# A change to a kernel

A Trainium2 kernel in raw Bass. Each change is traced through the code before it is run; then its result is given, and at the end why.

## The inputs

From the reference program:

~~~python
kernel_name = 'mk_seq_preln_d4_jaxref_r8_82fd76'
~~~

The reference program's inputs, by name, type and shape:

~~~text
L0_attn_x: float32 [2, 1024, 256]
L0_attn_Wq: float32 [256, 256]
L0_attn_bq: float32 [256]
L0_attn_Wk: float32 [256, 256]
L0_attn_bk: float32 [256]
L0_attn_Wv: float32 [256, 256]
L0_attn_bv: float32 [256]
L0_attn_Wo: float32 [256, 256]
L0_attn_bo: float32 [256]
L0_ffn_in_gamma: float32 [256]
L0_ffn_in_beta: float32 [256]
L0_ffn_agg_w: float32 [256, 256]
L0_ffn_agg_b: float32 [256]
L0_ffn_pn_gamma: float32 [256]
L0_ffn_pn_beta: float32 [256]
L0_ffn_d1_w: float32 [256, 1024]
L0_ffn_d1_b: float32 [1024]
L0_ffn_d2_w: float32 [1024, 256]
L0_ffn_d2_b: float32 [256]
L0_ffn_bc_w: float32 [256, 256]
L0_ffn_bc_b: float32 [256]
L0_ffn_gate_w: float32 [256, 256]
L0_ffn_gate_b: float32 [256]
L0_ffn_out_gamma: float32 [256]
L0_ffn_out_beta: float32 [256]
L1_attn_Wq: bfloat16 [4, 256, 256]
L1_attn_bq: bfloat16 [4, 256]
L1_attn_Wk: bfloat16 [4, 256, 256]
L1_attn_bk: bfloat16 [4, 256]
L1_attn_Wv: bfloat16 [4, 256, 256]
L1_attn_bv: bfloat16 [4, 256]
L1_attn_Wo: bfloat16 [4, 256, 256]
L1_attn_bo: bfloat16 [4, 256]
L1_ffn_w_norm: float32 [256]
L1_ffn_w_router: float32 [256, 32]
L1_ffn_w_gate: float32 [32, 256, 176]
L1_ffn_w_up: float32 [32, 256, 176]
L1_ffn_w_down: float32 [32, 176, 256]
L1_ffn_sw_gate: float32 [256, 704]
L1_ffn_sw_up: float32 [256, 704]
L1_ffn_sw_down: float32 [704, 256]
L1_ffn_w_shared_gate: float32 [256, 1]
L2_attn_ln_w: float32 [256]
L2_attn_ln_b: float32 [256]
L2_attn_in_proj_w: float32 [1288, 256]
L2_attn_dt_bias: float32 [8]
L2_attn_A_log: float32 [8]
L2_attn_Dp: float32 [8]
L2_attn_norm_w: float32 [512]
L2_attn_out_proj_w: float32 [256, 512]
L2_attn_fc1_w: float32 [1024, 256]
L2_attn_fc1_b: float32 [1024]
L2_attn_fc2_w: float32 [256, 1024]
L2_attn_fc2_b: float32 [256]
L2_ffn_gate_w: float32 [8, 256]
L2_ffn_expert_gate: float32 [8, 176, 256]
L2_ffn_expert_up: float32 [8, 176, 256]
L2_ffn_expert_down: float32 [8, 256, 176]
L2_ffn_shared_gate: float32 [352, 256]
L2_ffn_shared_up: float32 [352, 256]
L2_ffn_shared_down: float32 [256, 352]
L3_attn_w_qkvz: float32 [8192, 256]
L3_attn_w_ba: float32 [64, 256]
L3_attn_conv_w: float32 [6144, 1, 4]
L3_attn_A_log: float32 [32]
L3_attn_dt_bias: float32 [32]
L3_attn_norm_weight: float32 [64]
L3_attn_w_out: float32 [256, 2048]
L3_ffn_w_gate_up: float32 [2048, 256]
L3_ffn_w_proj: float32 [256, 1024]
~~~

## The kernel

This version passes the check below. Parts that the changes do not touch are left out, as marked.

~~~python
import numpy as np
from contextlib import ExitStack
import concourse.bass as bass
from concourse import mybir
FIRST_STAGE, LAST_STAGE = 0, 7
F32 = mybir.dt.float32
BF16 = mybir.dt.bfloat16
I32 = mybir.dt.int32
U32 = mybir.dt.uint32
ALU = mybir.AluOpType
ACT = mybir.ActivationFunctionType
AX = mybir.AxisListType
P = 128
B, S, H = 2, 1024, 256
T = B * S
NT = T // P
KC = H // P
# ... lines 18 to 21 left out
        sb = lambda name, shape, dt=F32: es.enter_context(nc.sbuf_tensor(name, shape, dt))
# ... lines 23 to 34 left out
        self.core, self.nc, self.tag, self.es, self.sems = core, core.nc, tag, ExitStack(), []
# ... lines 36 to 44 left out
    def sb(self, name, shape, dt=F32):
        return self.es.enter_context(self.nc.sbuf_tensor(f"{self.tag}_{name}", shape, dt))
    def sem(self, name):
        self.sems.append(self.nc.alloc_semaphore(f"{self.tag}_{name}"))
        return self.sems[-1]
# ... lines 50 to 57 left out
        block = ph.block()
        piece = lambda i: range(i * NT // PIECES, (i + 1) * NT // PIECES)
        @block.sync
        def _(sp):
            for i in range(PIECES):
                t0, t1 = piece(i).start, piece(i).stop
                sp.dma_start(core.x[:, t0:t1, :], core.dram["x"][:, t0:t1, :]).then_inc(loaded[i], 16)
        @block.vector
        def _(dve):
            for i in range(PIECES):
                dve.wait_ge(loaded[i], 16)
                for t in piece(i):
                    measure(core, dve, t)
        @block.gpsimd
        def _(pool):
            pool.memset(core.ident[:], 0.0).then_inc(filled, 1)
            pool.memset(core.ones[:], 1.0)
            for i, v in enumerate((1e-5, 1e-6, float(np.finfo(np.float32).eps), 1.0)):
                pool.memset(core.eps[:, i:i + 1], v)
            pool.wait_ge(filled, 1)
            pool.affine_select(out=core.ident[:], in_=core.ident[:], compare_op=ALU.not_equal, fill=1.0,
                               base=0, pattern=[[-1, P]], channel_multiplier=1).then_inc(shaped, 1)
            pool.wait_ge(shaped, 1)
# ... lines 81 to 87 left out
        h_ready, turned, copied = ph.sem("h"), ph.sem("turned"), ph.sem("copied")
        block = ph.block()
        @block.vector
        def _(dve):
            for t in range(NT):
                dve.bn_aggr(mv[:, t, :], core.stats[:, t, :]).then_inc(mv_ready, 1)
            dve.wait_ge(std_ready, 1)
            dve.reciprocal(rstd[:], std[:]).then_inc(rstd_ready, 1)
            dve.wait_ge(rstd_ready, 1)
            for t in range(NT):
                dve.tensor_scalar(core.h[:, t, :], core.x[:, t, :], mv[:, t, 0:1], rstd[:, t:t + 1],
                                  ALU.subtract, ALU.mult).then_inc(h_ready, 1)
        @block.scalar
        def _(act):
            act.wait_ge(mv_ready, NT)
            act.activation(std[:], mv[:, :, 1], ACT.Sqrt, bias=core.eps[:, 0:1]).then_inc(std_ready, 1)
            for u in range(NT // 2):
                act.wait_ge(turned, u + 1)
                act.activation(core.hT[:, :, u * 2 * P:(u + 1) * 2 * P],
                               core.ps[:, u % 4, :].rearrange("p (k n) -> p k n", k=KC), ACT.Copy).then_inc(copied, 1)
        @block.tensor
        def _(pe):
            for u in range(NT // 2):
                if u >= 4:
                    pe.wait_ge(copied, u - 3)
                pe.wait_ge(h_ready, 2 * u + 2)
                for k in range(KC):
                    for j in range(2):
                        c = k * 2 * P + j * P
                        last = pe.transpose(core.ps[:, u % 4, c:c + P], core.h[:, 2 * u + j, k * P:(k + 1) * P],
                                            core.ident[:])
                last.then_inc(turned, 1)
# ... lines 120 to 124 left out
def attention0(core):
    nc, ps, hT, dram = core.nc, core.ps, core.hT, core.dram
    with Phase(core, "a0") as ph:
        wqk = ph.sb("wqk", [P, HF0, KC, 4, P])
        wv, bv = ph.sb("wv", [P, KC, H]), ph.sb("bv", [P, H])
# ... lines 130 to 152 left out
        block = ph.block()
# ... lines 154 to 196 left out
        def _(sp):
            sp.dma_start(wqk[:, 0], dram["a0_wqk"][:, 0]).then_inc(wload0, 16)
            for dst, name in ((bqk, "a0_bqk"), (cos, "a0_cos"), (sin, "a0_sin"), (par, "a0_par")):
                sp.dma_start(dst[:], dram[name]).then_inc(const, 16)
            sp.dma_start(wqk[:, 1], dram["a0_wqk"][:, 1]).then_inc(wload1, 16)
            sp.dma_start(wv[:], dram["a0_wv"]).then_inc(wvload, 16)
            for dst, name in ((bv, "a0_bv"), (gather, "a0_gather"), (spread, "a0_spread"), (pick, "a0_pick"), (wo, "a0_wo")):
                sp.dma_start(dst[:], dram[name]).then_inc(const2, 16)
        @block.gpsimd
        def _(pool):
# ... lines 207 to 215 left out
            pool.affine_select(out=causalT[:], in_=causalT[:], compare_op=ALU.is_ge, fill=-1.0e30, base=0,
                               pattern=[[1, P]], channel_multiplier=-1).then_inc(idb, 1)
# ... lines 218 to 408 left out
        def _(dve):
# ... lines 410 to 464 left out
            def turned(u):
# ... lines 466 to 540 left out
    def __init__(self, eng, sem, base=0):
        self.eng, self.sem, self.base, self.n = eng, sem, base, 0
# ... lines 543 to 549 left out
def thought0(core):
    nc, ps, hT, dram = core.nc, core.ps, core.hT, core.dram
    with Phase(core, "f0") as ph:
# ... lines 553 to 570 left out
        block = ph.block()
        HALF = NT // B
# ... lines 573 to 576 left out
        over = lambda v: v.unsqueeze(1).broadcast_to([P, KC, B])
        @block.sync
        def _(sp):
            for dst, name in ((cols, "f0_cols"), (agg, "f0_agg"), (gate_w, "f0_gate_w")):
                sp.dma_start(dst[:], dram[name]).then_inc(load_first, 16)
            for dst, name in ((d1, "f0_d1"), (d2, "f0_d2"), (bc, "f0_bc"), (bc_b, "f0_bc_b"), (gate_b, "f0_row_gate_b"), (out_g, "f0_row_g"), (out_b, "f0_row_b")):
                src = dram[name]
                if name.startswith("f0_row"):
                    src = src.broadcast_to([P, H])
                sp.dma_start(dst[:], src).then_inc(load, 16)
# ... lines 587 to 744 left out
        def _(pool):
            pool.wait_ge(load, 16 * 7)
            for n in range(NT):
                pool.tensor_tensor(core.x[:, n, :], core.x[:, n, :], out_b[:], ALU.add)
            for n in range(NT):
                pool.wait_ge(gated, n + 1)
                pool.tensor_tensor(gate[:, n, :], gate[:, n, :], gate_b[:], ALU.add).then_inc(biased, 1)
            pool.wait_ge(bc_ready, 1)
            own = Chain(pool, pool_own)
            for b in range(B):
                for n in range(b * HALF, b * HALF + ON_POOL):
                    pool.wait_ge(sig, n // 4 + 1)
                    own.link(pool.tensor_tensor(o[:, n, :], gate[:, n, :], bcast[:, b, :], ALU.mult))
                    pool.tensor_tensor(o[:, n, :], o[:, n, :], core.h[:, n, :], ALU.add).then_inc(o_ready, 1)
# ... lines 759 to 774 left out
def attention1(core):
    nc, ps, hT, dram = core.nc, core.ps, core.hT, core.dram
    with Phase(core, "a1") as ph:
# ... lines 778 to 792 left out
        block = ph.block()
# ... lines 794 to 798 left out
        def _(sp):
            sp.dma_start(b16[:, 0:LAYERS1], dram["a1_b"]).then_inc(load0, 16)
            sp.dma_start(w16[:, 0], dram["a1_w"][:, 0]).then_inc(load0, 16)
            sp.dma_start(w16[:, 1:LAYERS1], dram["a1_w"][:, 1:]).then_inc(load, 16)
            ternary.transfers(sp)
# ... lines 804 to 935 left out
        def _(dve):
# ... lines 937 to 944 left out
            def layer(l, s):
# ... lines 946 to 960 left out
                for n in range(NT):
                    top, neg, row = nmax[:, n % 2:n % 2 + 1], nbias[:, n % 2:n % 2 + 1], rowc[:, n:n + 1]
# ... lines 963 to 1001 left out
SC = len(SM)
EG = 4
DROPPED = float(1 << 20)
def experts1(core):
    nc = core.nc
    with Phase(core, "m1") as outer:
        wv = outer.sb("wv", [P, TOP1, NT])
        gidx = outer.sb("gidx", [P, TOP1, NT], I32)
        rows_in = nc.dram_tensor("m1_rows_in", [E1 * CAP1, H], F32).ap()
        rows_out = nc.dram_tensor("m1_rows_out", [E1 * CAP1, H], F32).ap()
        sgu, sd = outer.sb("sgu", [P, KC, 2, FS1]), outer.sb("sd", [P, SC, H])
        sgate = outer.sb("sgate", [P, NT])
        wgu, wd = outer.sb("wgu", [P, 2, EG, KC, 2 * F1]), outer.sb("wd", [FH1, 2, EG, 2, H])
# ... lines 1015 to 1045 left out
def route1(core, rows_in, wv, gidx, sgu, sd, sgate, wgu, wd):
    nc, ps, hT, dram, x1 = core.nc, core.ps, core.hT, core.dram, core.h
    with Phase(core, "r1") as ph:
        wn, wr = ph.sb("wn", [P, H]), ph.sb("wr", [P, KC, E1 + 1])
        before, base = ph.sb("before", [P, P]), ph.sb("base", [P, E1])
        four_t, zero = ph.sb("four_t", [P, NT]), ph.sb("zero", [P, 2048])
# ... lines 1052 to 1063 left out
        silu, hid = ph.sb("silu", [P, 3, BANK]), ph.sb("hid", [P, 2, SC, BANK])
# ... lines 1065 to 1069 left out
        block = ph.block()
        NTB = T // BANK
        HALF = NT // 2
# ... lines 1073 to 1075 left out
        def _(sp):
            sp.dma_start(wn[:], dram["m1_wn"].broadcast_to([P, H])).then_inc(load, 16)
            for dst, name in ((wr, "m1_wr"), (sgu, "m1_sgu"), (sd, "m1_sd")):
                sp.dma_start(dst[:], dram[name]).then_inc(load, 16)
            sp.wait_ge(zeroed, 1)
            for i in range(4):
                sp.dma_start(rows_in.rearrange("(p r) n -> p (r n)", p=P)[:, i * 2048:(i + 1) * 2048],
                             zero[:]).then_inc(zero_put, 16)
            for g in range(2):
                sp.dma_start(wgu[:, g], dram["m1_wgu"][g].rearrange("p e k n -> p (e k n)")).then_inc(groups, 16)
                sp.dma_start(wd[:, g], dram["m1_wd"][g].rearrange("p e k n -> p (e k n)")).then_inc(groups, 16)
            sp.wait_ge(groups, 16 * 4)
        @block.gpsimd
        def _(pool):
# ... lines 1090 to 1092 left out
            pool.iota(base[:], pattern=[[CAP1, E1]], base=0, channel_multiplier=0,
                      allow_small_or_imprecise_dtypes=True).then_inc(consts, 1)
            pool.iota(four_t[:], pattern=[[TOP1, NT]], base=0, channel_multiplier=0,
                      allow_small_or_imprecise_dtypes=True).then_inc(consts, 1)
            pool.wait_ge(consts, 4)
            pool.affine_select(out=before[:], in_=before[:], compare_op=ALU.is_gt, fill=0.0, base=0,
                               pattern=[[1, P]], channel_multiplier=-1).then_inc(consts, 1)
# ... lines 1100 to 1103 left out
            for r in range(TOP1):
                pool.wait_ge(routed, r + 1)
                for t in range(NT):
                    pool.indirect_dma_start(out=rows_in, out_offset=bass.IndirectOffsetOnAxis(ap=sidx[:, r, t:t + 1], axis=0),
                                            in_=x1[:, t, :], in_offset=None, bounds_check=E1 * CAP1 - 1,
                                            oob_is_err=False).then_inc(scattered, 16)
# ... lines 1110 to 1227 left out
def expert_rows1(core, rows_in, rows_out, wgu, wd):
    nc, ps, dram = core.nc, core.ps, core.dram
    with Phase(core, "e1") as ph:
        xe, xeT = ph.sb("xe", [P, 2, EG, H]), ph.sb("xeT", [P, EG, KC, P])
        silu, hid = ph.sb("silu", [FH1, EG, 2, P]), ph.sb("hid", [FH1, EG, 2, P])
# ... lines 1233 to 1235 left out
        turned, xT_ready, gu, silu_ready, hid_ready, down, y_ready = (
            ph.sem(n) for n in ("turned", "xT", "gu", "silu", "hid", "down", "y"))
        block = ph.block()
        NG = E1 // EG
        xin = rows_in.rearrange("(g e p) n -> g p e n", e=EG, p=P)
        yout = rows_out.rearrange("(g e p) n -> g p e n", e=EG, p=P)
        @block.sync
        def _(sp):
            def one(ap, g, dims):
                return ap[bass.ds(g, 1)].rearrange(f"o p {dims} -> (o p) {dims}")
            for s in range(2):
                sp.dma_start(xe[:, s], one(xin, s, "e n")).then_inc(loaded[s], 16)
            with sp.Fori(1, NG // 2) as i:
                for s in range(2):
                    g = 2 * i + s
                    sp.wait_ge(down, g - 1)
                    sp.dma_start(wgu[:, s], one(dram["m1_wgu"], g, "e k n")).then_inc(loaded[s], 16)
                    sp.dma_start(wd[:, s], one(dram["m1_wd"], g, "e k n")).then_inc(loaded[s], 16)
                    sp.dma_start(xe[:, s], one(xin, g, "e n")).then_inc(loaded[s], 16)
# ... lines 1255 to 1303 left out
        def _(dve):
            with dve.Fori(0, NG // 2) as i:
                for s in range(2):
                    n = 2 * i + s
                    for b in range(2):
                        dve.wait_ge(turned, 2 * n + b + 1)
                        dve.tensor_copy(xeT[:, 2 * b:2 * b + 2].rearrange("p e k n -> p (e k n)"), ps[:, b, :]).then_inc(xT_ready, 1)
                    for e in range(EG):
                        dve.wait_ge(silu_ready, EG * n + e + 1)
                        dve.tensor_tensor(hid[:, e, :, :], ps[0:FH1, 2 + e, 2 * P:4 * P].rearrange("p (q n) -> p q n", q=2),
                                          silu[:, e, :, :], ALU.mult).then_inc(hid_ready, 1)
def combine1(core, rows_out, wv, gidx, sgu, sd, sgate):
    nc, ps = core.nc, core.ps
    RING = 8
    with Phase(core, "c1") as ph:
        row = ph.sb("row", [P, RING, H])
        silu, hid = ph.sb("silu", [P, 3, BANK]), ph.sb("hid", [P, 2, SC, BANK])
        fetched = [ph.sem(f"fetched{i}") for i in range(RING)]
        added, gu, silu_ready, hid_ready, down, x_added = (ph.sem(n) for n in ("added", "gu", "silu", "hid", "down", "x_added"))
        block = ph.block()
# ... lines 1324 to 1326 left out
        def _(pool):
            for n in range(NT * TOP1):
                t, r = n // TOP1, n % TOP1
                if n >= RING:
                    pool.wait_ge(added, n - RING + 1)
                pool.indirect_dma_start(out=row[:, n % RING, :], out_offset=None, in_=rows_out,
                                        in_offset=bass.IndirectOffsetOnAxis(ap=gidx[:, r, t:t + 1], axis=0),
                                        bounds_check=E1 * CAP1 - 1, oob_is_err=False).then_inc(fetched[n % RING], 16)
        @block.tensor
        def _(pe):
            shared_rows(pe, core, blocks, sgu, sd, hid, gu, hid_ready, down, x_added)
        @block.scalar
        def _(act):
            shared_silu(act, core, silu, gu, hid_ready, silu_ready)
        @block.vector
        def _(dve):
            def add_rows(t):
                for r in range(TOP1):
                    n = t * TOP1 + r
                    dve.wait_ge(fetched[n % RING], 16 * (n // RING + 1))
# ... lines 1347 to 1354 left out
            for b, tb in enumerate(blocks):
# ... lines 1356 to 1361 left out
                for j in range(4):
                    t = 4 * tb + j
                    dve.wait_ge(down, 2 * b + j // 2 + 1)
# ... lines 1365 to 1371 left out
def layout_experts1(a):
    g = lambda n: a["L1_ffn_" + n]
    gate, up = (g(n).reshape(E1 // EG, EG, KC, P, F1).transpose(0, 3, 1, 2, 4) for n in ("w_gate", "w_up"))
    sd = np.zeros((P, SC, H), np.float32)
# ... lines 1376 to 1391 left out
def affine_norm2(core):
    nc, ps, dram, h = core.nc, core.ps, core.dram, core.h
    with Phase(core, "n2") as ph:
# ... lines 1395 to 1397 left out
        load, stat, aggr, std_ready, own_dve, x_h, h_ready, turned, copied = (
            ph.sem(n) for n in ("load", "stat", "aggr", "std", "own_dve", "x_h", "h", "turned", "copied"))
        block = ph.block()
        @block.sync
        def _(sp):
            sp.dma_start(w[:], dram["s2_ln_w"]).then_inc(load, 16)
            sp.dma_start(b[:], dram["s2_ln_b"]).then_inc(load, 16)
        @block.gpsimd
        def _(pool):
            for t in range(NT):
                pool.tensor_tensor(core.x[:, t, :], core.x[:, t, :], h[:, t, :], ALU.add).then_inc(x_h, 1)
        @block.vector
        def _(dve):
            own = Chain(dve, own_dve)
            for t in range(NT):
                dve.bn_stats(stats[:, t, :], h[:, t, :]).then_inc(stat, 1)
            for t in range(NT):
                dve.wait_ge(stat, t + 1)
                dve.bn_aggr(mv[:, t, :], stats[:, t, :]).then_inc(aggr, 1)
            dve.wait_ge(std_ready, 1)
            own.link(dve.reciprocal(rstd[:], std[:]))
            for t in range(NT):
                dve.wait_ge(x_h, t + 1)
                dve.tensor_scalar(h[:, t, :], h[:, t, :], mv[:, t, 0:1], rstd[:, t:t + 1], ALU.subtract,
                                  ALU.mult).then_inc(h_ready, 1)
        @block.scalar
        def _(act):
            act.wait_ge(aggr, NT)
            act.activation(std[:], mv[:, :, 1], ACT.Sqrt, bias=core.eps[:, 0:1]).then_inc(std_ready, 1)
            act.wait_ge(load, 32)
            for u in range(NT // 2):
                act.wait_ge(turned, u + 1)
                for k in range(KC):
                    last = act.activation(core.hT[:, k, u * 2 * P:(u + 1) * 2 * P], ps[:, u % 4, k * 2 * P:(k + 1) * 2 * P], ACT.Identity,
                                          bias=b[:, k:k + 1], scale=w[:, k:k + 1])
                last.then_inc(copied, 1)
        @block.tensor
        def _(pe):
            for u in range(NT // 2):
                if u >= 4:
                    pe.wait_ge(copied, u - 3)
                pe.wait_ge(h_ready, 2 * u + 2)
                for k in range(KC):
                    for j in range(2):
                        c = k * 2 * P + j * P
                        last = pe.transpose(ps[:, u % 4, c:c + P], h[:, 2 * u + j, k * P:(k + 1) * P], core.ident[:])
                last.then_inc(turned, 1)
def scan_mlp2(core):
    nc, ps, hT, dram = core.nc, core.ps, core.hT, core.dram
    with Phase(core, "c2") as ph:
# ... lines 1448 to 1456 left out
        upto, after = ph.sb("upto", [P, P]), ph.sb("after", [P, P])
# ... lines 1458 to 1467 left out
        hid = core.h[:].rearrange("p t n -> p (t n)").rearrange("p (a m n) -> p a m n", a=2, m=MC2)
        (load_tok, load, load_mlp, const, tokp, tok_r, dt_e, dt_r, dA_r, bcp, bc_r, gp, g_r, own_dve, seg_in, segp,
         dec_e, cbp, m_r, x_r, xp_r, intra, interp, upd, inter_r, st_r, y_r, y2_r, ss_r, sd_r, na_r,
         ring_p, evicted, out_p, x_added, biased, op_r) = (ph.sem(n) for n in (
# ... lines 1472 to 1474 left out
        block = ph.block()
        SEG, CB, RING, INTRA, INTER, UPD, OUT = 0, 1, (2, 3), 4, 5, 6, 7
        order = [b * NQ + c for c in range(NQ) for b in range(B)]
# ... lines 1478 to 1494 left out
        def _(sp):
            sp.dma_start(wtok[:], dram["s2_wtok"]).then_inc(load_tok, 16)
            sp.dma_start(dtb[:], dram["s2_dtb"].broadcast_to([P, NH2])).then_inc(load_tok, 16)
            for dst, name in ((wbc, "s2_wbc"), (wz, "s2_wz")):
                sp.dma_start(dst[:], dram[name]).then_inc(load, 16)
            for dst, name, n in ((na, "s2_alog", NH2), (dp, "s2_dp", NH2)):
                sp.dma_start(dst[:], dram[name].broadcast_to([P, n])).then_inc(load, 16)
            sp.dma_start(b2[:], dram["s2_b2"].broadcast_to([P, H])).then_inc(load_mlp, 16)
            for dst, name in ((f1, "s2_f1"), (b1, "s2_b1"), (op, "s2_op"), (nw, "s2_nw"), (f2, "s2_f2")):
                sp.dma_start(dst[:], dram[name]).then_inc(load_mlp, 16)
        @block.gpsimd
        def _(pool):
# ... lines 1507 to 1513 left out
            pool.affine_select(out=upto[:], in_=upto[:], compare_op=ALU.is_ge, fill=0.0, base=0,
                               pattern=[[1, P]], channel_multiplier=-1).then_inc(const, 1)
            pool.affine_select(out=after[:], in_=after[:], compare_op=ALU.is_gt, fill=0.0, base=0,
                               pattern=[[-1, P]], channel_multiplier=1).then_inc(const, 1)
            pool.affine_select(out=notyet[:], in_=notyet[:], compare_op=ALU.is_ge, fill=-1.0e30, base=0,
                               pattern=[[0, 4], [1, P]], channel_multiplier=-1).then_inc(const, 1)
# ... lines 1520 to 1527 left out
            for n, t in enumerate(order):
                s = n % 2
                if n >= 2:
                    pool.wait_ge(y_r, n - 1)
# ... lines 1532 to 1541 left out
        def _(pe):
# ... lines 1543 to 1620 left out
            def within(n):
                s = n % 2
                pe.wait_ge(m_r, 2 * n + 2)
                if n >= 1:
                    pe.wait_ge(y_r, n)
# ... lines 1626 to 1690 left out
        def _(act):
# ... lines 1692 to 1724 left out
            def turn_copy(n):
# ... lines 1726 to 1728 left out
                act.activation(yT[:, n % 3, :], ps[:, bank("turn", n), :], ACT.Copy).then_inc(evicted, 1)
# ... lines 1730 to 1737 left out
            for t in range(NT):
                act.wait_ge(tokp, t + 1)
                act.activation(tok[:, t, :], ps[:, t % 4, 0:2 * P], ACT.Copy).then_inc(tok_r, 1)
# ... lines 1741 to 1776 left out
        def _(dve):
# ... lines 1778 to 1837 left out
            for i in range(NT + 2):
# ... lines 1839 to 1858 left out
                if i < NT:
# ... lines 1860 to 1866 left out
                    dve.tensor_tensor(y[:, s, :], ps[:, INTRA, :], inter[:, s, :], ALU.add).then_inc(y_r, 1)
                    dve.wait_ge(y_r, n + 1)
# ... lines 1869 to 1877 left out
def layout_mixer2(a):
# ... lines 1879 to 1881 left out
    tokw = np.concatenate([x, bm, dt]).T
    c = cm.reshape(KV2, J2, N2, H).transpose(1, 0, 2, 3).reshape(J2, P, H)
    wbc = np.concatenate([bm[None], c]).transpose(2, 0, 1)
    return {"s2_ln_w": as_cols(g("ln_w")), "s2_ln_b": as_cols(g("ln_b")), "s2_wtok": k_major(tokw), "s2_wz": k_major(z.T),
            "s2_wbc": wbc.reshape(KC, P, 1 + J2, P).transpose(1, 0, 2, 3), "s2_dtb": g("dt_bias")[None], "s2_alog": g("A_log")[None],
            "s2_dp": g("Dp")[None], "s2_nw": as_cols(g("norm_w")), "s2_op": k_major(g("out_proj_w").T),
            "s2_f1": k_major(g("fc1_w").T), "s2_b1": as_cols(g("fc1_b")), "s2_f2": k_major(g("fc2_w").T),
            "s2_b2": g("fc2_b")[None]}
E2, I2, SH2 = 8, 176, 352
TOP2 = 2
SM2 = [min(P, SH2 - c) for c in range(0, SH2, P)]
SC2 = len(SM2)
# ... lines 1894 to 1912 stand in the diff
        pe.wait_ge(hid_r, n - 2)
    for s in range(2):
        for k in range(KC):
            last = pe.matmul(core.ps[0:m, 2 * (n % 3) + s, :], sgu[:, k, s, c * P:c * P + m], core.hT[:, k, tb * BANK:(tb + 1) * BANK],
                             start=(k == 0), stop=(k == KC - 1))
    last.then_inc(gu, 1)
def shared_down2(pe, core, b, sd, hid, hid_r, down, x_added):
    pe.wait_ge(hid_r, (b + 1) * SC2)
    for j in range(4):
        if b >= 1 and j % 2 == 0:
            pe.wait_ge(x_added, 4 * b + j - 2)
        for c in range(SC2):
            last = pe.matmul(core.ps[:, 6 + j // 2, (j % 2) * H:(j % 2 + 1) * H], hid[0:SM2[c], b, c, j * P:(j + 1) * P], sd[0:SM2[c], c, :],
                             start=(c == 0), stop=(c == SC2 - 1))
        if j % 2:
            last.then_inc(down, 1)
def shared_silu2(act, core, silu, gu, hid_r, silu_r):
    for n in range(2 * SC2):
        m = SM2[n % SC2]
        act.wait_ge(gu, n + 1)
# ... lines 1933 to 1942 stand in the diff
        pad = 2 * E2
        lmax, lsum, linv = ph.sb("lmax", [P, NT]), ph.sb("lsum", [P, NT]), ph.sb("linv", [P, NT])
        ex, prob, left = ph.sb("ex", [P, NT, E2]), ph.sb("prob", [P, NT, pad]), ph.sb("left", [P, NT, pad])
        top = ph.sb("top", [P, NT, 8])
        mask, cnt, pos = ph.sb("mask", [P, NT, E2]), ph.sb("cnt", [P, NT, E2]), ph.sb("pos", [P, NT, E2])
        offs, prod, got = ph.sb("offs", [P, NT + 1, E2]), ph.sb("prod", [P, NT, E2]), ph.sb("got", [P, TOP2, NT])
        over, passed = ph.sb("over", [P, E2, NT]), ph.sb("passed", [P, TILES2, E2])
# ... lines 1950 to 1958 stand in the diff
        LOG, CNT = 7, 6
        @block.sync
        def _(sp):
# ... lines 1962 to 1969 stand in the diff
                sp.dma_start(wd[:, e], dram["e2_ed"][e]).then_inc(experts, 16)
            sp.wait_ge(experts, 16 * 2 * E2)
# ... lines 1972 to 1977 stand in the diff
                      allow_small_or_imprecise_dtypes=True).then_inc(consts, 1)
            pool.iota(steps[:], pattern=[[P, NT]], base=0, channel_multiplier=0,
                      allow_small_or_imprecise_dtypes=True).then_inc(consts, 1)
            pool.iota(tiles[:], pattern=[[1, TILES2]], base=0, channel_multiplier=0,
                      allow_small_or_imprecise_dtypes=True).then_inc(consts, 1)
# ... lines 1983 to 1994 stand in the diff
        def _(pe):
            pe.wait_ge(load_r, 16)
            for t in range(NT):
                for k in range(KC):
                    last = pe.matmul(ps[:, LOG, t * E2:(t + 1) * E2], hT[:, k, t * P:(t + 1) * P], wr[:, k, :], start=(k == 0),
                                     stop=(k == KC - 1))
            last.then_inc(logit, 1)
            pe.wait_ge(load, 16 * 2)
            for c in range(SC2 - 1):
                shared_up2(pe, core, 0, c, 0, sgu, gu, hid_r)
            pe.wait_ge(mask_r, 1)
            pe.wait_ge(consts, 6)
            flat = mask[:].rearrange("p t e -> p (t e)")
            pe.matmul(ps[:, CNT, 0:NT * E2], before[:], flat, start=True, stop=True)
            pe.matmul(ps[:, CNT, NT * E2:2 * NT * E2], core.ones[:], flat, start=True, stop=True).then_inc(counted, 1)
            shared_up2(pe, core, 0, SC2 - 1, 0, sgu, gu, hid_r)
            pe.wait_ge(routed, 1)
            shared_down2(pe, core, 0, sd, hid, hid_r, down, x_added)
            for c in range(SC2):
                shared_up2(pe, core, 1, c, 1, sgu, gu, hid_r)
# ... lines 2015 to 2020 stand in the diff
        @block.vector
        def _(dve):
            own = Chain(dve, own_dve)
            dve.wait_ge(logit, 1)
            dve.wait_ge(consts, 6)
            lg = ps[:, LOG, 0:NT * E2].rearrange("p (t e) -> p t e", e=E2)
# ... lines 2027 to 2035 left out
            own.link(dve.memset(top[:, :, TOP2:8], 2.0))
# ... lines 2037 to 2062 left out
            for r in range(TOP2):
                chosen(got[:, r, :], r, pos[:])
                dve.tensor_copy(idx[:, r, :], got[:, r, :]).then_inc(routed, 1)
            own.link(dve.tensor_tensor(passed[:], ends[:].unsqueeze(1).broadcast_to([P, TILES2, E2]),
                                       tiles[:].unsqueeze(2).broadcast_to([P, TILES2, E2]), ALU.is_le))
            own.link(dve.tensor_reduce(owner[:], passed[:], AX.X, ALU.add))
            own.link(dve.tensor_scalar(owner[:], owner[:], float(E2 - 1), None, ALU.min))
            dve.tensor_copy(eid[:], owner[:])
# ... lines 2071 to 2075 left out
            for r in range(TOP2):
                chosen(wv[:, r, :], r, ex[:])
            for b in range(2):
                for c in range(SC2):
                    n, m = b * SC2 + c, SM2[c]
                    dve.wait_ge(silu_r, n + 1)
                    dve.tensor_tensor(hid[0:m, b, c, :], ps[0:m, 2 * (n % 3) + 1, :], silu[0:m, n % 3, :], ALU.mult).then_inc(hid_r, 1)
                for j in range(4):
                    t = 4 * b + j
                    dve.wait_ge(down, 2 * b + j // 2 + 1)
                    dve.tensor_tensor(core.x[:, t, :], ps[:, 6 + j // 2, (j % 2) * H:(j % 2 + 1) * H], core.x[:, t, :],
                                      ALU.add).then_inc(x_added, 1)
def expert_rows2(core, rows_in, rows_out, eid, wgu, wd):
# ... lines 2089 to 2111 stand in the diff
            def turn_in(i):
                s = i % WR
                pe.wait_ge(loaded[s], 16 * (i // WR + 1))
                if i >= 2:
                    pe.wait_ge(xT_r, i - 1)
                for k in range(KC):
                    last = pe.transpose(ps[:, XT + i % 2, k * P:(k + 1) * P], x[:, s, k * P:(k + 1) * P], core.ident[:])
                last.then_inc(turned, 1)
            def gate_up(i):
                e = pe.value_load(eid[0:1, i:i + 1], min_val=0, max_val=E2 - 1)
                pe.wait_ge(xT_r, i + 1)
                if i >= 2:
                    pe.wait_ge(hid_r, i - 1)
                for k in range(KC):
                    last = pe.matmul(ps[:, GU + i % 2, 0:2 * I2], xT[:, i % 2, k, :], wgu[:, bass.ds(e, 1), k, :].rearrange("p o n -> p (o n)"), start=(k == 0), stop=(k == KC - 1))
                last.then_inc(gu, 1)
            def turn_hid(i):
                pe.wait_ge(hid_r, i + 1)
                if i >= 2:
                    pe.wait_ge(hT_r, i - 1)
                for c, m in enumerate(IM2):
                    last = pe.transpose(ps[0:m, HT + i % 2, c * P:(c + 1) * P], hid[:, i % 2, c * P:c * P + m], core.ident[:])
                last.then_inc(hturned, 1)
            def project_down(i):
                e = pe.value_load(eid[0:1, i:i + 1], min_val=0, max_val=E2 - 1)
                pe.wait_ge(hT_r, i + 1)
                if i >= 2:
                    pe.wait_ge(y_r, i - 1)
                for c, m in enumerate(IM2):
                    last = pe.matmul(ps[:, Y + i % 2, 0:H], hidT[0:m, i % 2, c, :], wd[0:m, bass.ds(e, 1), c, :].rearrange("p o n -> p (o n)"), start=(c == 0), stop=(c == IC2E - 1))
                last.then_inc(down, 1)
            turn_in(0)
            for i in range(TILES2 + 2):
                if i + 1 < TILES2:
                    turn_in(i + 1)
                if i < TILES2:
                    gate_up(i)
                if 0 <= i - 1 < TILES2:
                    turn_hid(i - 1)
                if 0 <= i - 2 < TILES2:
                    project_down(i - 2)
        @block.scalar
        def _(act):
            for i in range(TILES2 + 2):
                if i < TILES2:
                    act.wait_ge(gu, i + 1)
                    if i >= 2:
                        act.wait_ge(hid_r, i - 1)
                    act.activation(silu[:, i % 2, :], ps[:, GU + i % 2, 0:I2], ACT.Silu).then_inc(silu_r, 1)
                if i >= 2:
                    n = i - 2
                    act.wait_ge(down, n + 1)
# ... lines 2164 to 2173 stand in the diff
                dve.wait_ge(turned, i + 1)
# ... lines 2175 to 2180 stand in the diff
                    copy_in(i + 1)
                if i < TILES2:
                    dve.wait_ge(silu_r, i + 1)
                    if i >= 2:
                        dve.wait_ge(hturned, i - 1)
                    dve.tensor_tensor(hid[:, i % 2, :], ps[:, GU + i % 2, I2:2 * I2], silu[:, i % 2, :], ALU.mult).then_inc(hid_r, 1)
                if i >= 1:
                    n = i - 1
                    dve.wait_ge(hturned, n + 1)
                    if n >= 2:
                        dve.wait_ge(down, n - 1)
# ... lines 2192 to 2214 stand in the diff
                for c in range(SC2):
                    shared_up2(pe, core, b, c, tb, sgu, gu, hid_r)
                shared_down2(pe, core, b, sd, hid, hid_r, down, x_added)
        @block.scalar
        def _(act):
            shared_silu2(act, core, silu, gu, hid_r, silu_r)
# ... lines 2221 to 2233 stand in the diff
            def inner(b, c):
                n, m = b * SC2 + c, SM2[c]
                dve.wait_ge(silu_r, n + 1)
                dve.tensor_tensor(hid[0:m, b, c, :], ps[0:m, 2 * (n % 3) + 1, :], silu[0:m, n % 3, :], ALU.mult).then_inc(hid_r, 1)
            def add_shared(b, pair):
                for j in (2 * pair, 2 * pair + 1):
                    t = 4 * blocks[b] + j
                    dve.wait_ge(down, 2 * b + pair + 1)
# ... lines 2242 to 2265 left out
            dve.wait_ge(added, TOP2 * NT)
            measure(core, dve, NT - 1)
def layout_experts2(a):
    g = lambda n: a["L2_ffn_" + n]
    sd, ed = np.zeros((P, SC2, H), np.float32), np.zeros((E2, P, IC2E, H), np.float32)
# ... lines 2271 to 2281 left out
HALF = CH3
# ... lines 2283 to 2301 left out
def gates3(core, ct, beta, gl, eg, egr, gcs):
    nc, ps, hT, dram = core.nc, core.ps, core.hT, core.dram
    with Phase(core, "b3") as ph:
        wba, dtb, na = ph.sb("wba", [P, KC, 4 * PAIRS3]), ph.sb("dtb", [4 * PAIRS3, 1]), ph.sb("na", [P, PAIRS3])
        z = ph.sb("z", [4 * PAIRS3, T])
        load, zp, zd, bap, beta_r, va_r, own, mag_r, ln_r, na_r, gl_r, sums, e_r = (
            ph.sem(n) for n in ("load", "zp", "zd", "bap", "beta", "va", "own", "mag", "ln", "na", "gl", "sums", "e"))
        block = ph.block()
# ... lines 2310 to 2319 left out
        def _(sp):
            sp.dma_start(ct[:], dram["d3_const"]).then_inc(load, 16)
            sp.dma_start(wba[:], dram["d3_wba"]).then_inc(load, 16)
            sp.dma_start(dtb[:], dram["d3_dtb"]).then_inc(load, 16)
            for h in range(2):
                sp.dma_start(na[64 * h:64 * h + 64], dram["d3_alog"][h:h + 1].broadcast_to([64, PAIRS3])).then_inc(load, 16)
# ... lines 2326 to 2351 left out
        def _(act):
# ... lines 2353 to 2369 left out
            act.activation(flat(eg), flat(eg), ACT.Copy, scale=-1.0).then_inc(e_r, 1)
# ... lines 2371 to 2392 left out
def heads3(core, ct, beta, gl, eg, egr, gcs):
    nc, ps, hT, dram = core.nc, core.ps, core.hT, core.dram
    with Phase(core, "h3") as ph:
# ... lines 2396 to 2405 left out
        gm, dec, xT, mT, wc, u_, pT, st = (compact(n) for n in ("gm", "dec", "xT", "mT", "wc", "u", "pT", "st"))
# ... lines 2407 to 2424 left out
        (load, wkload, wqload, wvload, wzload, woload, const, proj, ev, pz, zv, cv_d, gm_d, trk, trv, ksq_d, own, sse_d,
         sqv_r, bep_d, k_ev, v_ev, seg, dec_d, db_d, eg_p, egx, qe_d, qsq_d, kk, nt_d, at_d,
         nc_d, nc3_d, xt_d, nq_d, nd_d, sub, xm_d, xd_d, nx, y_d, y4_d, xy, x_d, tt, xtx, uw_p, w_d, u_d, wk, mt_d, pt_d,
         s_p, s_d, loc, o_p, o_d, sqo_d, sqa, ms_p, lnd, rs_d, rz, on_d, y_p, xa) = (ph.sem(n) for n in names)
        block = ph.block()
# ... lines 2430 to 2448 left out
        turned = lambda n: ps[:, n:n + 2, :].rearrange("p a (j n) -> p a j n", n=HALF)
        wide = lambda n: ps[:, n:n + 2, :].rearrange("p a (j w n) -> p a j w n", w=2, n=HALF)
# ... lines 2451 to 2505 left out
        def _(pool):
# ... lines 2507 to 2523 left out
            def solve(f):
# ... lines 2525 to 2530 left out
                for k in range(DB3 - 1):
                    below, left = DB3 - 1 - k, k + 1
                    column = grid(nd)[:, k + 1:DB3, k:k + 1].broadcast_to([P, below, left])
                    row = xb[:, k * DB3:k * DB3 + left].unsqueeze(1).broadcast_to([P, below, left])
# ... lines 2535 to 2539 left out
            def spread(f, p):
                pool.wait_ge(gm_d, 2 * p[0] + 2) if p else pool.wait_ge(xm_d, 2 * f[0] + 2)
                pool.wait_ge(x_d, 2 * f[0] + 2)
                for r in (1, 3):
                    pool.tensor_tensor(xT[quarter(r), :, side(r)], xx[quarter(r), 1, :, :], one(r), ALU.mult).then_inc(xt_d, 1)
# ... lines 2545 to 2564 left out
            def start(f, p):
                pool.tensor_copy(identb[:], core.ident[:]).then_inc(const, 1)
                pool.tensor_copy(notyet[:], ct[:, NOTYET].unsqueeze(1).broadcast_to([P, GC3, HALF])).then_inc(const, 1)
                pool.memset(xT[:], 0.0).then_inc(const, 1)
# ... lines 2569 to 2598 left out
        def _(pe):
            pe.wait_ge(const, 3)
            def hold(sem, value):
                pe.wait_ge(sem, value)
# ... lines 2603 to 3274 left out
        self.core = core
# ... lines 3276 to 3281 left out
        core.t3_q = core.nc.dram_tensor("t3_q", [P, W3], BF16).ap()
# ... lines 3283 to 3316 left out
def ternary3(core):
# ... lines 3318 to 3321 left out
    with Phase(core, "t3") as ph:
        wgu = ph.sb("wgu", [P, KC, 2 * HID3], BF16)
# ... lines 3324 to 3327 left out
        silu, hid, sq = ph.sb("silu", [P, 3, BANK]), ph.sb("hid", [P, MC3, BANK]), ph.sb("sq", [P, 2, MC3, BANK])
# ... lines 3329 to 3332 left out
        idb, turned, copied, split, stored = (ph.sem(n) for n in ("idb", "turned", "copied", "split", "stored"))
        gu, silu_r, hid_r, sq_r, added, ssum, std_r, rinv_r, out_p, x_added, high_r, rest_r, mid_r, low_r = (
            ph.sem(n) for n in ("gu", "silu", "hid", "sq", "added", "ssum", "std", "rinv", "out", "x", "high", "rest", "mid", "low"))
        block = ph.block()
# ... lines 3337 to 3342 left out
        def _(sp):
            for i, load in enumerate(loads):
                piece = slice(i * W3 // PIECES, (i + 1) * W3 // PIECES)
                sp.dma_start(hi[:, piece], core.t3_q[:, piece]).then_inc(load, 16)
            for t in range(0, NT, 2):
                sp.wait_ge(x_added, t + 2)
                sp.dma_start(core.dram["out"][:, t:t + 2, :], core.x[:, t:t + 2, :]).then_inc(stored, 16)
            sp.wait_ge(stored, 16 * NT // 2)
# ... lines 3351 to 3498 left out
        core = Core(nc, es, dram)
# ... lines 3500 to 3523 left out
~~~

## The check

Each version is built for the chip and then run in the instruction-level simulator with its race detector on. The run must end, and the outputs must be finite and agree with the reference within bounds. A version can fail by a data race, a semaphore race, a deadlock, NaN or inf, wrong values, a read of memory that it has not written, or a refusal by the build. The simulator fills memory that was never written with NaN and refuses most reads of bytes that still belong to an earlier tile.

## Change 1, to the kernel above

~~~diff
--- before.py
+++ after.py
@@ -1894,19 +1894,19 @@
 IM2 = [min(P, I2 - c) for c in range(0, I2, P)]
 IC2E = len(IM2)
 TILES2 = TOP2 * NT + E2 - 1
+RW2 = H + 1
 def experts2(core):
     nc = core.nc
     with Phase(core, "e2") as outer:
         wv = outer.sb("wv", [P, TOP2, NT])
-        idx = outer.sb("idx", [P, TOP2, NT], I32)
         eid = outer.sb("eid", [P, TILES2], I32)
-        rows_in = nc.dram_tensor("e2_rows_in", [TILES2 * P, H], F32).ap()
-        rows_out = nc.dram_tensor("e2_rows_out", [TILES2 * P, H], F32).ap()
+        rows_in = nc.dram_tensor("e2_rows_in", [TILES2 * P, RW2], F32).ap()
+        rows_out = nc.dram_tensor("e2_rows_out", [TOP2 * T, H], F32).ap()
         sgu, sd = outer.sb("sgu", [P, KC, 2, SH2]), outer.sb("sd", [P, SC2, H])
         wgu, wd = outer.sb("wgu", [P, E2, KC, 2 * I2]), outer.sb("wd", [P, E2, IC2E, H])
-        route2(core, rows_in, wv, idx, eid, sgu, sd, wgu, wd)
+        route2(core, rows_in, wv, eid, sgu, sd, wgu, wd)
         expert_rows2(core, rows_in, rows_out, eid, wgu, wd)
-        combine2(core, rows_out, wv, idx, sgu, sd)
+        combine2(core, rows_out, wv, sgu, sd)
 def shared_up2(pe, core, b, c, tb, sgu, gu, hid_r):
     n, m = b * SC2 + c, SM2[c]
     if n >= 3:
@@ -1933,10 +1933,13 @@
         if n >= 3:
             act.wait_ge(hid_r, n - 2)
         act.activation(silu[0:m, n % 3, :], core.ps[0:m, 2 * (n % 3), :], ACT.Silu).then_inc(silu_r, 1)
-def route2(core, rows_in, wv, idx, eid, sgu, sd, wgu, wd):
+def route2(core, rows_in, wv, eid, sgu, sd, wgu, wd):
     nc, ps, hT, dram = core.nc, core.ps, core.hT, core.dram
-    ZW = TILES2 * H // 4
+    ZN = 3
+    ZW = TILES2 * RW2 // ZN
     with Phase(core, "r2") as ph:
+        idx = ph.sb("idx", [P, TOP2, NT], I32)
+        wide = ph.sb("wide", [P, TOP2, NT, RW2])
         wr = ph.sb("wr", [P, KC, E2])
         before, zero = ph.sb("before", [P, P]), ph.sb("zero", [P, ZW])
         two_t, steps, tiles = ph.sb("two_t", [P, NT]), ph.sb("steps", [P, NT]), ph.sb("tiles", [P, TILES2])
@@ -1950,9 +1953,9 @@
         need, ends, base, owner = ph.sb("need", [P, E2]), ph.sb("ends", [P, E2]), ph.sb("base", [P, E2]), ph.sb("owner", [P, TILES2])
         silu, hid = ph.sb("silu", [P, 3, BANK]), ph.sb("hid", [P, 2, SC2, BANK])
         (load_r, load, zeroed, zero_put, consts, logit, ex_in, ex_r, own_dve, mask_r, counted, routed, scattered, gu, silu_r, hid_r,
-         down, x_added, experts) = (ph.sem(n) for n in (
+         down, x_added, experts, widened) = (ph.sem(n) for n in (
              "load_r", "load", "zeroed", "zero_put", "consts", "logit", "ex_in", "ex", "own_dve", "mask", "counted", "routed",
-             "scattered", "gu", "silu", "hid", "down", "x", "experts"))
+             "scattered", "gu", "silu", "hid", "down", "x", "experts", "widened"))
         block = ph.block()
         NTB = T // BANK
         each = lambda v: v.unsqueeze(2).broadcast_to([P, NT, E2])
@@ -1962,8 +1965,8 @@
             sp.dma_start(wr[:], dram["e2_wr"]).then_inc(load_r, 16)
             for dst, name in ((sgu, "e2_sgu"), (sd, "e2_sd")):
                 sp.dma_start(dst[:], dram[name]).then_inc(load, 16)
-            sp.wait_ge(zeroed, 1)
-            for i in range(4):
+            sp.wait_ge(zeroed, 2)
+            for i in range(ZN):
                 sp.dma_start(rows_in.rearrange("(p r) n -> p (r n)", p=P)[:, i * ZW:(i + 1) * ZW], zero[:]).then_inc(zero_put, 16)
             for e in range(E2):
                 sp.dma_start(wgu[:, e], dram["e2_egu"][e]).then_inc(experts, 16)
@@ -1972,6 +1975,8 @@
         @block.gpsimd
         def _(pool):
             pool.memset(zero[:], 0.0).then_inc(zeroed, 1)
+            pool.wait_ge(zeroed, 1)
+            pool.memset(zero[:].rearrange("p (r n) -> p r n", n=RW2)[:, :, H:H + 1], DROPPED).then_inc(zeroed, 1)
             pool.memset(before[:], 1.0).then_inc(consts, 1)
             pool.memset(prob[:], 2.0).then_inc(consts, 1)
             pool.iota(two_t[:], pattern=[[TOP2, NT]], base=0, channel_multiplier=0,
@@ -1983,12 +1988,17 @@
             pool.wait_ge(consts, 5)
             pool.affine_select(out=before[:], in_=before[:], compare_op=ALU.is_gt, fill=0.0, base=0,
                                pattern=[[1, P]], channel_multiplier=-1).then_inc(consts, 1)
-            pool.wait_ge(zero_put, 16 * 4)
+            for r in range(TOP2):
+                pool.iota(wide[:, r, :, H], pattern=[[P, NT]], base=r * T, channel_multiplier=1,
+                          allow_small_or_imprecise_dtypes=True).then_inc(consts, 1)
+            pool.wait_ge(zero_put, 16 * ZN)
+            pool.wait_ge(widened, TOP2)
+            pool.wait_ge(consts, 6 + TOP2)
             for r in range(TOP2):
                 pool.wait_ge(routed, r + 1)
                 for t in range(NT):
                     pool.indirect_dma_start(out=rows_in, out_offset=bass.IndirectOffsetOnAxis(ap=idx[:, r, t:t + 1], axis=0),
-                                            in_=core.h[:, t, :], in_offset=None, bounds_check=TILES2 * P - 1,
+                                            in_=wide[:, r, t, :], in_offset=None, bounds_check=TILES2 * P - 1,
                                             oob_is_err=False).then_inc(scattered, 16)
             pool.wait_ge(scattered, 16 * NT * TOP2)
         @block.tensor
@@ -2015,6 +2025,8 @@
             shared_down2(pe, core, 1, sd, hid, hid_r, down, x_added)
         @block.scalar
         def _(act):
+            for r in range(TOP2):
+                act.activation(wide[:, r, :, 0:H], core.h[:], ACT.Copy).then_inc(widened, 1)
             act.wait_ge(ex_in, 1)
             act.activation(ex[:], ex[:], ACT.Exp).then_inc(ex_r, 1)
             shared_silu2(act, core, silu, gu, hid_r, silu_r)
@@ -2089,23 +2101,34 @@
     nc, ps, dram = core.nc, core.ps, core.dram
     WR = 8
     with Phase(core, "g2") as ph:
-        x, xT = ph.sb("x", [P, WR, H]), ph.sb("xT", [P, 2, KC, P])
+        x, xT = ph.sb("x", [P, WR, RW2]), ph.sb("xT", [P, 2, KC, P])
+        dest = ph.sb("dest", [P, TILES2], I32)
         silu, hid, hidT = ph.sb("silu", [P, 2, I2]), ph.sb("hid", [P, 2, I2]), ph.sb("hidT", [P, 2, IC2E, P])
         y = ph.sb("y", [P, WR, H])
         loaded = [ph.sem(f"loaded{i}") for i in range(WR)]
         stored = [ph.sem(f"stored{i}") for i in range(WR)]
-        turned, xT_r, gu, silu_r, hid_r, hturned, hT_r, down, y_r = (
-            ph.sem(n) for n in ("turned", "xT", "gu", "silu", "hid", "hturned", "hidT", "down", "y"))
+        turned, xT_r, gu, silu_r, hid_r, hturned, hT_r, down, y_r, dest_r = (
+            ph.sem(n) for n in ("turned", "xT", "gu", "silu", "hid", "hturned", "hidT", "down", "y", "dest"))
         block = ph.block()
         XT, GU, HT, Y = 0, 2, 4, 6
         xin = rows_in.rearrange("(g p) n -> g p n", p=P)
-        yout = rows_out.rearrange("(g p) n -> g p n", p=P)
+        @block.gpsimd
+        def _(pool):
+            for n in range(TILES2):
+                pool.wait_ge(dest_r, n + 1)
+                pool.wait_ge(y_r, n + 1)
+                pool.indirect_dma_start(out=rows_out, out_offset=bass.IndirectOffsetOnAxis(ap=dest[:, n:n + 1], axis=0),
+                                        in_=y[:, n % WR, :], in_offset=None, bounds_check=TOP2 * T - 1,
+                                        oob_is_err=False).then_inc(stored[n % WR], 16)
+            for s in range(WR):
+                pool.wait_ge(stored[s], 16 * len(range(s, TILES2, WR)))
         @block.sync
         def _(sp):
             for i in range(TILES2):
                 s = i % WR
                 if i >= WR:
                     sp.wait_ge(turned, i - WR + 1)
+                    sp.wait_ge(dest_r, i - WR + 1)
                 sp.dma_start(x[:, s], xin[i]).then_inc(loaded[s], 16)
         @block.tensor
         def _(pe):
@@ -2164,10 +2187,6 @@
                     if n >= WR:
                         act.wait_ge(stored[n % WR], 16 * (n // WR))
                     act.activation(y[:, n % WR, :], ps[:, Y + n % 2, 0:H], ACT.Copy).then_inc(y_r, 1)
-                    act.wait_ge(y_r, n + 1)
-                    act.dma_start(yout[n], y[:, n % WR]).then_inc(stored[n % WR], 16)
-            for s in range(WR):
-                act.wait_ge(stored[s], 16 * len(range(s, TILES2, WR)))
         @block.vector
         def _(dve):
             def copy_in(i):
@@ -2175,6 +2194,7 @@
                 if i >= 2:
                     dve.wait_ge(gu, i - 1)
                 dve.tensor_copy(xT[:, i % 2].rearrange("p k n -> p (k n)"), ps[:, XT + i % 2, 0:KC * P]).then_inc(xT_r, 1)
+                dve.tensor_copy(dest[:, i:i + 1], x[:, i % WR, H:H + 1]).then_inc(dest_r, 1)
             copy_in(0)
             for i in range(TILES2 + 1):
                 if i + 1 < TILES2:
@@ -2192,23 +2212,23 @@
                     for c, m in enumerate(IM2):
                         last = dve.tensor_copy(hidT[0:m, n % 2, c, :], ps[0:m, HT + n % 2, c * P:(c + 1) * P])
                     last.then_inc(hT_r, 1)
-def combine2(core, rows_out, wv, idx, sgu, sd):
+def combine2(core, rows_out, wv, sgu, sd):
     nc, ps = core.nc, core.ps
     with Phase(core, "c2m") as ph:
-        row = ph.sb("row", [P, TOP2 * NT, H])
+        row = ph.sb("row", [P, TOP2, NT, H])
         silu, hid = ph.sb("silu", [P, 3, BANK]), ph.sb("hid", [P, 2, SC2, BANK])
-        fetched = [ph.sem(f"fetched{i}") for i in range(NT)]
+        GT = 4
+        fetched = [ph.sem(f"fetched{i}") for i in range(NT // GT)]
         added, gu, silu_r, hid_r, down, x_added = (ph.sem(n) for n in ("added", "gu", "silu", "hid", "down", "x"))
         block = ph.block()
         NTB = T // BANK
         blocks = range(NTB // 2, NTB)
-        @block.gpsimd
-        def _(pool):
-            for t in range(NT):
+        yin = rows_out.rearrange("(r t p) n -> r p t n", r=TOP2, p=P)
+        @block.sync
+        def _(sp):
+            for g in range(NT // GT):
                 for r in range(TOP2):
-                    pool.indirect_dma_start(out=row[:, TOP2 * t + r, :], out_offset=None, in_=rows_out,
-                                            in_offset=bass.IndirectOffsetOnAxis(ap=idx[:, r, t:t + 1], axis=0),
-                                            bounds_check=TILES2 * P - 1, oob_is_err=False).then_inc(fetched[t], 16)
+                    sp.dma_start(row[:, r, g * GT:(g + 1) * GT, :], yin[r][:, g * GT:(g + 1) * GT, :]).then_inc(fetched[g], 16)
         @block.tensor
         def _(pe):
             for b, tb in enumerate(blocks):
@@ -2221,13 +2241,13 @@
         @block.vector
         def _(dve):
             def add_rows(t):
-                dve.wait_ge(fetched[t], 16 * TOP2)
+                dve.wait_ge(fetched[t // GT], 16 * TOP2)
                 for r in range(TOP2):
                     if TOP2 * t + r >= 1:
                         dve.wait_ge(added, TOP2 * t + r)
                     if r == 0 and t >= NT // 2:
                         dve.wait_ge(x_added, t - NT // 2 + 1)
-                    dve.scalar_tensor_tensor(out=core.x[:, t, :], in0=row[:, TOP2 * t + r, :], scalar=wv[:, r, t:t + 1],
+                    dve.scalar_tensor_tensor(out=core.x[:, t, :], in0=row[:, r, t, :], scalar=wv[:, r, t:t + 1],
                                              in1=core.x[:, t, :], op0=ALU.mult, op1=ALU.add).then_inc(added, 1)
                     if r == 0 and t >= 1:
                         measure(core, dve, t - 1)
~~~

### Trace

1. Hunks in order.
- `experts2`: adds `RW2 = H + 1` = 257; `rows_in` becomes [TILES2·P, 257], `rows_out` [TOP2·T, H]; `idx` leaves the outer phase.
- `route2` head: `ZN = 3`, `ZW = TILES2 * RW2 // ZN`; `idx` and the new `wide` [P, 2, 16, 257] are local; `zero` is [P, ZW].
- New semaphore `widened`.
- Sync queue: waits `zeroed` ≥ 2, issues 3 zero DMAs.
- Pool: second memset of `zero`, column H set to `DROPPED`.
- Pool: two iotas into `wide[:, r, :, H]` on `consts`; waits on `zero_put`, `widened`, `consts`; scatter source is `wide[:, r, t, :]`.
- Scalar: two copies of `core.h` into `wide[:, r, :, 0:H]`.
- `expert_rows2`: `x` widened to 257, new `dest`, `dest_r`; Pool scatters `y` into `rows_out`; Sync waits on `dest_r`.
- Scalar store of `y` and its final waits removed.
- Vector `copy_in`: copy of column H into `dest`.
- `combine2`: `row` is [P, 2, 16, H], 4 `fetched` semaphores, plain DMAs replace gathers.
- `add_rows`: waits `fetched[t // GT]`, reads `row[:, r, t, :]`.

2. Zero fill. NT = 16, TILES2 = 32 + 8 − 1 = 39. ZW = 39·257 // 3 = 10023 // 3 = 3341 = 13·257 exactly. Each partition owns 39 rows; the slices 0:3341, 3341:6682, 6682:10023 cover all of them, each beginning on a row boundary, so column 256 of every row receives `DROPPED`. Could the two memsets or the DMAs overlap? `pool.wait_ge(zeroed, 1)` stands between the memsets and `sp.wait_ge(zeroed, 2)` precedes the DMAs. `zero_put` reaches 48, which `16 * ZN` waits for in full.

3. Space in `route2`, bytes per partition. Before, in the expert tensors: `wgu` 8·2·352·4 = 22528, `wd` 8·2·256·4 = 16384, `sgu` 5632, `sd` 3072, `wv`/`idx`/`eid` about 412. Phase: `zero` was 2496·4 = 9984, now 13364; `wide` 2·16·257·4 = 32896; `silu` 6144 and `hid` 12288 if BANK = 512; small tensors about 8 KiB. `core.x`, `core.h`, `core.hT` are 16384 each. The sum is about 49152 + 48028 + 13364 + 32896 + 18432 + 8200 ≈ 170000 bytes, 166 KiB, against the roughly 208 KiB usable that the Trainium skill, "SBUF — State Buffer", gives. Other `Core` tensors are left out; the printed ones leave about 40 KiB.

4. `consts` on Pool. Increments in issue order: `before` 1, `prob` 2, `two_t` 3, `steps` 4, `tiles` 5, then `wait_ge(consts, 5)`, `affine_select` 6, and now iota r=0 7, iota r=1 8. `pool.wait_ge(consts, 6 + TOP2)` = 8 is the total, so it covers both iotas before the first scatter.

5. Suspicion: TensorE and VectorE keep `wait_ge(consts, 6)`, formerly the total and now below it. Can the first iota supply the sixth increment while `affine_select` is still writing `before`? No wait lies between the two. The Trainium skill, "GPSIMD Engine Reference", warns that consecutive Pool instructions are no barrier between the Q7 cores, but states that an instruction completes only when all eight cores are done, and that each core starts instruction N+1 after finishing its share of N. Iota complete therefore means every core has finished its share of `affine_select`, so value 6 still implies `before` is processed by all cores. The matmul on `before[:]` is also behind `pe.wait_ge(mask_r, 1)`. All increments come from one engine in queue order; how the detector treats a partial wait on a compute semaphore the Trainium skill does not say. This stays the weakest spot, with no fault shown by the lines.

6. Contents of `wide`. Iota value at (p, r, t) = r·T + 128·t + p: first 0, for r=0, t=15, p=127 2047, last 4095; exact in fp32. The output `wide[:, r, :, H]` has 16 elements at step 257, matching `[[P, NT]]`. ScalarE writes columns 0:256, disjoint bytes from column 256; `widened` reaches 2 and `pool.wait_ge(widened, TOP2)` precedes the scatters. `core.h` is written in an earlier phase; in the printed lines of `route2` only `core.x` is updated. The copy is SBUF to SBUF fp32, 16×256 on both sides, and sits ahead of `act.wait_ge(ex_in, 1)` with no wait of its own, so no cycle forms. `idx` is written by VectorE before `routed` and read only within this phase now.

7. Scatter into `rows_in`: source rows are 257 wide, as are the destination rows; bounds 39·128 − 1 = 4991 unchanged. Rows never scattered keep zeros and `DROPPED`. `scattered` is waited to 512 before the phase ends.

8. `x` ring. Tile i loads slot i % 8. `copy_in(i)` waits `turned` ≥ i+1, which TensorE raises after waiting `loaded[s]` ≥ 16·(i//8+1), so the read of `x[:, i % WR, H:H + 1]` follows the load. Reuse: i = 8 waits `turned` ≥ 1 and `dest_r` ≥ 1; i = 38 waits both ≥ 31, tile 30 in slot 6. `dest_r` counts one per `copy_in`, 0 to 38, total 39. Transposes read columns 0:256 only. Each `dest` column is written once; 1048576 and 0..4095 convert exactly to int32.

9. `y` ring. Pool for n waits `dest_r` ≥ n+1 and `y_r` ≥ n+1, replacing the removed `act.wait_ge(y_r, n + 1)`. ScalarE still waits `stored[n % WR]` ≥ 16·(n//8) before overwriting: n = 8 waits 16, n = 38 waits 64 on slot 6. Only one DMA per slot is in flight, because scatter n needs `y_r` ≥ n+1, which needs scatter n−8 done. Final waits moved to Pool: slots 0–6 80, slot 7 64. Scatter n depends on no later scatter, so the ring cannot lock.

10. Scatter into `rows_out`. Padding rows carry 1048576 > 4095 and fall to `bounds_check` with `oob_is_err=False`. Does a dropped index still give the full 16? The Trainium skill, "DMA: Bandwidth & Descriptors", states that on the software path all 16 engines post their increment whatever the shape, which covers wholly empty trailing tiles. Each (r, token) pair lands on one row of `rows_in`: tiles needed are at most 39, so none is dropped, given unique `idx`; the lines computing `pos` are left out. Destinations are then unique and all 4096 rows get written. The 39 scatters touch disjoint rows of one tensor, those fewer than eight apart with no mutual order, disjoint only through data; the old gather form needed the same uniqueness for its results.

11. `combine2`. `yin[r][p, t]` is row r·2048 + 128·t + p, the iota formula of step 6. `fetched[g]` receives two DMAs, 32 in total, and `16 * TOP2` waits for all of it: t = 0..3 use g = 0, t = 15 uses g = 3. `row` stays 32 KiB, each part written once. `wv[:, r, t]` pairs with the same r as `idx[:, r, t]`.

12. Weighing. No certain fault appears. Ranked risks: the `consts` ≥ 6 waits with two more increments behind them (semaphore race), closed by per-core order on Pool; concurrent indirect scatters into `rows_out`, closed by unique destinations. The riskiest new access is the read of `x[:, i % WR, H:H + 1]`, closed by `sp.wait_ge(dest_r, i - WR + 1)`. The forecast is a pass.

Verdict before the run: it passes the check (chance of passing: 72 in 100).

### Result

The version passed the check.

## Why change 1 passed

A near version failed with a data race:

~~~text
RaceCondition: Single-core race (core 0)
WRITE(e2_rows_out) without proper synchronization with prior op WRITE(e2_rows_out) that updates g2_stored5 to 16, but this WRITE only waited on g2_stored5 >= 0 since its last clear or decrement (200 increments before that are not counted). Both are SDMA packets (numbered per (queue, engine) ring, over the whole run, in the order their producers registered them): prior is packets on SWDGE queue 0 (qPoolDynamic) engines 12,13,14,15 (#165 on engine 0); current is packets on SWDGE queue 0 (qPoolDynamic) engines 4,5,6,7,8,9,10,11,12,13,14,15 (#171 on engine 0): the two DMAs spray these bytes over t [cut]
[cut]
~~~

From that version to this one (the hunks that bear on the fault; one other is left out):

~~~diff
--- before.py
+++ after.py
@@ -1902,5 +1902,5 @@
         eid = outer.sb("eid", [P, TILES2], I32)
         rows_in = nc.dram_tensor("e2_rows_in", [TILES2 * P, RW2], F32).ap()
-        rows_out = nc.dram_tensor("e2_rows_out", [P + TOP2 * T, H], F32).ap()
+        rows_out = nc.dram_tensor("e2_rows_out", [TOP2 * T, H], F32).ap()
         sgu, sd = outer.sb("sgu", [P, KC, 2, SH2]), outer.sb("sd", [P, SC2, H])
         wgu, wd = outer.sb("wgu", [P, E2, KC, 2 * I2]), outer.sb("wd", [P, E2, IC2E, H])
@@ -1966,5 +1966,5 @@
             for dst, name in ((sgu, "e2_sgu"), (sd, "e2_sd")):
                 sp.dma_start(dst[:], dram[name]).then_inc(load, 16)
-            sp.wait_ge(zeroed, 1)
+            sp.wait_ge(zeroed, 2)
             for i in range(ZN):
                 sp.dma_start(rows_in.rearrange("(p r) n -> p (r n)", p=P)[:, i * ZW:(i + 1) * ZW], zero[:]).then_inc(zero_put, 16)
@@ -1976,4 +1976,6 @@
         def _(pool):
             pool.memset(zero[:], 0.0).then_inc(zeroed, 1)
+            pool.wait_ge(zeroed, 1)
+            pool.memset(zero[:].rearrange("p (r n) -> p r n", n=RW2)[:, :, H:H + 1], DROPPED).then_inc(zeroed, 1)
             pool.memset(before[:], 1.0).then_inc(consts, 1)
             pool.memset(prob[:], 2.0).then_inc(consts, 1)
@@ -1988,5 +1990,5 @@
                                pattern=[[1, P]], channel_multiplier=-1).then_inc(consts, 1)
             for r in range(TOP2):
-                pool.iota(wide[:, r, :, H], pattern=[[P, NT]], base=P + r * T, channel_multiplier=1,
+                pool.iota(wide[:, r, :, H], pattern=[[P, NT]], base=r * T, channel_multiplier=1,
                           allow_small_or_imprecise_dtypes=True).then_inc(consts, 1)
             pool.wait_ge(zero_put, 16 * ZN)
@@ -2117,5 +2119,5 @@
                 pool.wait_ge(y_r, n + 1)
                 pool.indirect_dma_start(out=rows_out, out_offset=bass.IndirectOffsetOnAxis(ap=dest[:, n:n + 1], axis=0),
-                                        in_=y[:, n % WR, :], in_offset=None, bounds_check=P + TOP2 * T - 1,
+                                        in_=y[:, n % WR, :], in_offset=None, bounds_check=TOP2 * T - 1,
                                         oob_is_err=False).then_inc(stored[n % WR], 16)
             for s in range(WR):
~~~

The fragile place is the Pool scatter in `expert_rows2`: 39 `indirect_dma_start(out=rows_out, ...)` with no order between those fewer than eight apart, since scatter n waits only on `dest_r` and `y_r`. It is safe only while no two of these unordered scatters write the same row. Of the 39·128 = 4992 rows of `rows_in`, 4096 carry a destination and 896 are padding. The line `pool.memset(zero[:]...[:, :, H:H + 1], DROPPED)` gives padding rows 1048576, which `bounds_check=TOP2 * T - 1` (4095) drops; `sp.wait_ge(zeroed, 2)` holds the fill DMAs until that column is set.

The near version lacked that memset. Padding rows kept destination 0, in bounds under `P + TOP2 * T - 1` (4223), with real rows shifted by `base=P + r * T`. Every tile with padding wrote row 0. The message names two writes of `e2_rows_out` on `qPoolDynamic`, the earlier raising `g2_stored5` to 16, which is tile 5's scatter, the later not waiting on it. By the diff, row 0 is the one row that padding of different tiles shares, since real destinations start at row 128; the printed part of the message does not give the address.

The rule, from the message: two DMA writes to the same bytes need proper synchronization between them, such as a semaphore wait. The Trainium skill, "DMA: Bandwidth & Descriptors", agrees that a shared queue orders no writes. The line by which the near version read `rows_out` is left out; real rows began at row 128, so it had no need to read row 0, and damage on a chip is not shown (not run).

The trace in hindsight. The forecast was right. Step 10 decided it, with step 2: padding rows carry 1048576 and are dropped, so the unordered scatters write disjoint rows, the risk the near version ran into. The pass settles, for this build and the simulator only, the partial `wait_ge(consts, 6)` waits of step 5, the space of step 3 and the full increment from scatters with dropped indices. Step 3 rested on a guessed BANK = 512 and left-out `Core` tensors; step 10 on left-out lines for unique `idx`, and it stretched a statement about transfer shape to dropped indices. Step 12 named the `x` column read as riskiest; the near run points to the `rows_out` scatter, ranked second.

To carry over. When several indirect scatters into one DRAM tensor are in flight with no wait between them, work out the index that padding rows carry: an in-bounds shared row such as 0 makes the scatters collide, while an index above `bounds_check`, with `oob_is_err=False`, drops those writes.
